# A change to a kernel

A Trainium2 kernel in Tile for eight cores. Each change is traced through the code before it is run; then its result is given, and at the end why.

## The inputs

From the reference program:

~~~python
kernel_name = 'mk_adj_seq_d1_adj_r2_a7f8b7'
~~~

The reference program's inputs, by name, type and shape, before any split over the cores:

~~~text
x: bfloat16 [8, 1024, 256]
adj: bfloat16 [8, 1024, 1024]
L0_gnn_Wq: bfloat16 [256, 256]
L0_gnn_bq: bfloat16 [256]
L0_gnn_Wk: bfloat16 [256, 256]
L0_gnn_bk: bfloat16 [256]
L0_gnn_Wv: bfloat16 [256, 256]
L0_gnn_bv: bfloat16 [256]
L0_gnn_Wo: bfloat16 [256, 256]
L0_gnn_bo: bfloat16 [256]
L0_gnn_gamma: bfloat16 [256]
L0_gnn_beta: bfloat16 [256]
~~~

## The kernel

This version passes the check below.

~~~python
import math
import concourse.bass as bass
from concourse import mybir
from concourse.libnrt import ArmIdentity, PhysicalAddress, get_dma_mask_from_physical
from concourse.masks import make_identity
BF = mybir.dt.bfloat16
F32 = mybir.dt.float32
AF = mybir.ActivationFunctionType
OP = mybir.AluOpType
N, D, H, DK = 1024, 256, 8, 32
NT = N // 128
CH = [(0, 2), (2, 2), (4, 2), (6, 1), (7, 1)]
SCALE = 1.0 / math.sqrt(DK)
LOGICAL = [ArmIdentity(k, n=128).logical for k in range(128)]
def input_shard_spec():
    b = ("core_a", "core_b", "hbm")
    return {"x": (b, None, None), "adj": (b, None, None)}
def kernel(tc, ins, outs):
    nc = tc.nc
    x, adj, out = ins["x"][:, :, :], ins["adj"][:, :, :], outs[0][:, :, :]
    W = {k: ins["L0_gnn_W" + k][:, :] for k in "qkvo"}
    B = {k: ins["L0_gnn_b" + k][:] for k in "qkvo"}
    with (
        tc.tile_pool(name="const", bufs=1) as cp,
        tc.tile_pool(name="work", bufs=8) as wp,
        tc.tile_pool(name="small", bufs=4) as sp,
        tc.tile_pool(name="ps_s", bufs=3, space=bass.MemoryType.PSUM) as ps_s,
        tc.tile_pool(name="ps_o", bufs=1, space=bass.MemoryType.PSUM) as ps_o,
        tc.tile_pool(name="ps_m", bufs=1, space=bass.MemoryType.PSUM) as ps_m,
    ):
        ident = cp.tile([128, 128], BF, name="ident")
        make_identity(nc, ident[:])
        xr = x[0].rearrange("(p t) d -> p t d", t=NT)
        ar = adj[0].rearrange("(p t) k -> p t k", t=NT)
        xs = [cp.tile([128, 2, D], BF, name=f"xs{i}") for i in range(4)]
        wn = {k: cp.tile([128, 2, D], BF, name=f"wn_{k}") for k in "qkvo"}
        adjn = [cp.tile([128, nt, N], BF, name=f"adjn{c}") for c, (_, nt) in enumerate(CH)]
        bqk = cp.tile([4, 128], BF, name="bqk")
        bv2 = cp.tile([2, 128], BF, name="bv2")
        bo = cp.tile([1, D], BF, name="bo")
        gb = cp.tile([128, 2, D], BF, name="gb")
        def load_x(eng, i):
            eng.dma_start(xs[i][:], xr[:, 2 * i : 2 * i + 2, :])
        def load_w(eng, k):
            eng.dma_start(wn[k][:], W[k].rearrange("(a p) d -> p a d", p=128))
        def load_adj(eng, c):
            t0, nt = CH[c]
            eng.dma_start(adjn[c][:], ar[:, t0 : t0 + nt, :])
        load_x(nc.sync, 0)
        nc.scalar.dma_start(wn["k"][:, 0, :], W["k"][0:128, :])
        nc.sync.dma_start(wn["q"][:, 0, :], W["q"][0:128, :])
        nc.scalar.dma_start(bqk[0:2, :], B["q"].rearrange("(g p) -> g p", p=128))
        nc.scalar.dma_start(bqk[2:4, :], B["k"].rearrange("(g p) -> g p", p=128))
        load_x(nc.sync, 1)
        load_x(nc.sync, 2)
        load_x(nc.sync, 3)
        load_w(nc.sync, "v")
        load_adj(nc.sync, 0)
        nc.sync.dma_start(wn["k"][:, 1, :], W["k"][128:256, :])
        nc.sync.dma_start(wn["q"][:, 1, :], W["q"][128:256, :])
        load_adj(nc.sync, 1)
        load_w(nc.sync, "o")
        nc.sync.dma_start(bv2[:], B["v"].rearrange("(g p) -> g p", p=128))
        nc.sync.dma_start(bo[:], B["o"].unsqueeze(0))
        nc.sync.dma_start(gb[:, 0, :], ins["L0_gnn_gamma"][:].unsqueeze(0).to_broadcast([128, D]))
        nc.sync.dma_start(gb[:, 1, :], ins["L0_gnn_beta"][:].unsqueeze(0).to_broadcast([128, D]))
        for c in range(2, len(CH)):
            load_adj(nc.sync, c)
        one = cp.tile([128, 128], BF, name="one")
        nc.vector.memset(one[:], 1.0)
        mhalf = cp.tile([128, 2], F32, name="mhalf")
        nc.vector.memset(mhalf[:], -0.5)
        warm = sp.tile([128, 1], F32, name="warm")
        nc.scalar.activation(warm[:], mhalf[:, 0:1], AF.Exp)
        wT = {k: cp.tile([128, 2, D], BF, name=f"wT_{k}") for k in "qkvo"}
        xT = cp.tile([128, 2, N], BF, name="xT")
        qT = cp.tile([128, 2, N], BF, name="qT")
        kT = cp.tile([128, 2, N], BF, name="kT")
        v_sb = cp.tile([128, NT, H, DK + 1], BF, name="v_sb")
        nc.vector.memset(v_sb[:, :, :, DK : DK + 1], 1.0)
        adjT = [cp.tile([128, NT, nt, 128], BF, name=f"adjT{c}") for c, (_, nt) in enumerate(CH)]
        bT = cp.tile([128, 4], F32, name="bT")
        bvT = cp.tile([128, 2], BF, name="bvT")
        brow = cp.tile([1, D], BF, name="brow")
        onat = [cp.tile([128, nt, 2, 128], BF, name=f"onat{c}") for c, (_, nt) in enumerate(CH)]
        oT = [cp.tile([128, 2, nt * 128], BF, name=f"oT{c}") for c, (_, nt) in enumerate(CH)]
        ysb = [cp.tile([128, nt, D], BF, name=f"ysb{c}") for c, (_, nt) in enumerate(CH)]
        recv = [cp.tile([128, 8, nt * D], BF, name=f"recv{c}") for c, (_, nt) in enumerate(CH)]
        outv = out.rearrange("r (p t) d -> p r t d", t=NT)
        S_, V_ = nc.scalar, nc.vector
        LAST = len(CH) - 1
        fins = {}
        def ps(pool, shape, dt):
            if pool == "s":
                return ps_s.tile(shape, dt, name="s_ps", tag="s")
            if pool == "o":
                return ps_o.tile(shape, dt, name="o_ps", tag="o")
            return ps_m.tile(shape, dt, name="m_ps", tag="m")
        def evict(eng, dst, src, bias=None):
            if eng is nc.scalar:
                if bias is None:
                    nc.scalar.copy(dst, src)
                else:
                    nc.scalar.activation(dst, src, AF.Identity, bias=bias)
            elif bias is None:
                nc.vector.tensor_copy(dst, src)
            else:
                nc.vector.tensor_scalar(dst, src, bias, None, op0=OP.add)
        def w_mm(pt, k, gs):
            for a in range(2):
                for n, g in enumerate(gs):
                    nc.tensor.transpose(
                        pt[:, a, n * 128 : (n + 1) * 128], wn[k][:, g, a * 128 : (a + 1) * 128], ident[:]
                    )
        def x_mm(pt, i):
            for a in range(2):
                for j in range(2):
                    nc.tensor.transpose(
                        pt[:, a, j * 128 : (j + 1) * 128], xs[i][:, j, a * 128 : (a + 1) * 128], ident[:]
                    )
        def proj_mm(pp, k, g, i):
            for a in range(2):
                nc.tensor.matmul(
                    pp, wT[k][:, a, g * 128 : (g + 1) * 128], xT[:, a, i * 256 : (i + 1) * 256], start=(a == 0), stop=(a == 1)
                )
        def w_step(k, pool="m"):
            pt = ps(pool, [128, 2, 256], BF)
            w_mm(pt, k, [0, 1])
            return lambda: evict(V_, wT[k][:], pt[:])
        def wkq1_step():
            pt = ps("m", [128, 2, 2, 128], BF)
            w_mm(pt[:, 0], "k", [1])
            w_mm(pt[:, 1], "q", [1])
            def ev():
                evict(V_, wT["k"][:, :, 128:256], pt[:, 0])
                evict(V_, wT["q"][:, :, 128:256], pt[:, 1])
            return ev
        def p_step(k, g, pairs, pool="m", eng=V_):
            pp = ps(pool, [128, len(pairs) * 256], F32)
            for n, i in enumerate(pairs):
                proj_mm(pp[:, n * 256 : (n + 1) * 256], k, g, i)
            dst = (kT if k == "k" else qT)[:, g, pairs[0] * 256 : (pairs[-1] + 1) * 256]
            col = (2 if k == "k" else 0) + g
            return lambda: evict(eng, dst, pp[:], bias=bT[:, col : col + 1])
        def v_step(i, pool="m"):
            pp = ps(pool, [128, 2, D], F32)
            for j in range(2):
                for a in range(2):
                    nc.tensor.matmul(
                        pp[:, j, :], xT[:, a, (2 * i + j) * 128 : (2 * i + j + 1) * 128], wT["v"][:, a, :],
                        start=(a == 0), stop=(a == 1),
                    )
            return lambda: evict(
                V_, v_sb[:, 2 * i : 2 * i + 2, :, 0:DK], pp[:].rearrange("p t (h d) -> p t h d", h=H)
            )
        def brow_step():
            pt = ps("m", [128, 2], BF)
            nc.tensor.transpose(pt[:], bv2[:], ident[0:2, 0:2])
            nc.vector.tensor_copy(bvT[:], pt[:])
            pb = ps("m", [1, D], F32)
            for a in range(2):
                nc.tensor.matmul(pb[:], bvT[:, a : a + 1], wT["o"][:, a, :], start=(a == 0), stop=False)
            nc.tensor.matmul(pb[:], one[0:1, 0:1], bo[:], start=False, stop=True)
            return lambda: evict(V_, brow[:], pb[:])
        def adj_step(c, hf, pool="m"):
            nt = CH[c][1]
            nj = 8 // nt
            pt = ps(pool, [128, nj, nt, 128], BF)
            src = adjn[c][:].rearrange("p t (k j) -> p t j k", j=NT)
            for j in range(nj):
                for t in range(nt):
                    nc.tensor.transpose(pt[:, j, t, :], src[:, t, hf * nj + j, :], ident[:])
            return lambda: nc.vector.tensor_scalar(
                adjT[c][:, hf * nj : hf * nj + nj, :, :], pt[:], 1e-8, None, op0=OP.max
            )
        def o_step(c, gs, pool="m"):
            nt = CH[c][1]
            pt = ps(pool, [128, len(gs), nt, 128], BF)
            for n, g in enumerate(gs):
                for t in range(nt):
                    nc.tensor.transpose(pt[:, n, t, :], onat[c][:, t, g, :], ident[:])
            return lambda: evict(
                V_, oT[c][:, gs[0] : gs[-1] + 1, :], pt[:].rearrange("p g t q -> p g (t q)")
            )
        pys = {}
        def y_res(c, pool="m"):
            t0, nt = CH[c]
            py = pys[c] = ps(pool, [128, nt, D], F32)
            for t in range(nt):
                tt = t0 + t
                nc.tensor.matmul(py[:, t, :], ident[:], xs[tt // 2][:, tt % 2, :], start=(t == 0), stop=False,
                                 skip_group_check=True)
                nc.tensor.matmul(py[:, t, :], one[0:1, 0:128], brow[:], start=False, stop=False, skip_group_check=True)
        def y_proj(c, gs):
            nt = CH[c][1]
            for t in range(nt):
                for g in gs:
                    nc.tensor.matmul(
                        pys[c][:, t, :], oT[c][:, g, t * 128 : (t + 1) * 128], wT["o"][:, g, :],
                        start=False, stop=(g == 1), skip_group_check=True,
                    )
        lns, pows = {}, {}
        def ln_a(c):
            nt = CH[c][1]
            st = sp.tile([128, nt, 6], F32, name="st")
            lns[c] = st
            for t in range(nt):
                nc.vector.bn_stats(st[:, t, :], pys[c][:, t, :])
        def ln_b(c):
            nt = CH[c][1]
            py, st = pys[c], lns[c]
            mv = sp.tile([128, nt, 2], F32, name="mv")
            rs = sp.tile([128, nt], F32, name="rs")
            z = sp.tile([128, nt, D], F32, name="z")
            for t in range(nt):
                nc.vector.bn_aggr(mv[:, t, :], st[:, t, :])
            nc.vector.tensor_scalar(rs[:], mv[:, :, 1], 1e-5, None, op0=OP.add)
            pows[c] = lambda: nc.gpsimd.tensor_tensor(rs[:], rs[:], mhalf[:, 0:nt], op=OP.pow)
            for t in range(nt):
                nc.vector.scalar_tensor_tensor(
                    z[:, t, :], py[:, t, :], mv[:, t, 0:1], gb[:, 0, :], op0=OP.subtract, op1=OP.mult
                )
            def fin():
                for t in range(nt):
                    nc.vector.scalar_tensor_tensor(
                        ysb[c][:, t, :], z[:, t, :], rs[:, t : t + 1], gb[:, 1, :], op0=OP.mult, op1=OP.add
                    )
            fins[c] = fin
        with tc.collective(
            replica_groups=[list(range(8))], shared_outs=[r[:] for r in recv], sems=len(CH)
        ) as cc:
            def exchange(c):
                t0, nt = CH[c]
                for arm in tc.SwitchCoreId([mybir.EngineType.Pool, mybir.EngineType.SP], n=128):
                    me = arm.logical % 8
                    base = int(arm) // 8 * 8
                    zero = next(PhysicalAddress.from_phys(k) for k in range(base, base + 8) if LOGICAL[k] % 8 == 0)
                    if me:
                        cc.remote_dma(
                            recv[c][:, me, :],
                            ysb[c][:].rearrange("p t d -> p (t d)"),
                            remote_sem=cc.sems[c],
                            pid=zero.pnc,
                            routing_id=zero.rid,
                            dma_engine_mask=get_dma_mask_from_physical(arm.pa.phys, zero.phys),
                        )
                    else:
                        total = sum(
                            bin(get_dma_mask_from_physical(k, zero.phys)).count("1")
                            for k in range(base, base + 8)
                            if k != zero.phys
                        )
                        if c == 0:
                            cc.wait_entry_barrier(synchronizes=[recv[0][:]])
                        cc.wait_inc(cc.sems[c], total, acquire=[recv[c][:]])
                        nc.sync.dma_start(outv[:, 0, t0 : t0 + nt, :], ysb[c][:])
                        nc.sync.dma_start(
                            outv[:, 1:8, t0 : t0 + nt, :],
                            recv[c][:, 1:8, :].rearrange("p r (t d) -> p r t d", t=nt),
                        )
            bats = []
            for c, (t0, nt) in enumerate(CH):
                for g in range(2):
                    nb = 2 * nt
                    bats += [(c, g, i, nb) for i in range(nb)]
            n = len(bats)
            sps, pes, pms, ops = {}, {}, {}, {}
            fill = [None]
            def score(b):
                c, g, i, nb = bats[b]
                t0, nt = CH[c]
                nk = NT // nb
                s = [ps("s", [128, 2, nk, nt * 128], F32) for _ in range(2)]
                for k2 in range(nk):
                    kt = i * nk + k2
                    for h in range(4):
                        r = h * DK
                        nc.tensor.matmul(
                            s[h // 2][:, h % 2, k2, :],
                            kT[r : r + DK, g, kt * 128 : (kt + 1) * 128],
                            qT[r : r + DK, g, t0 * 128 : (t0 + nt) * 128],
                            start=True,
                            stop=True,
                        )
                sps[b] = s
            def soft(b):
                pes[b] = wp.tile([128, 4, 512], BF, name="pe")
                s = sps.pop(b)
                for lo, hi in [(0, 2), (2, 4)] if b < n - 1 else [(0, 2), (2, 3), (3, 4)]:
                    pr = lo // 2
                    nc.scalar.activation(
                        pes[b][:, lo:hi, :],
                        s[pr][:, lo - 2 * pr : hi - 2 * pr].rearrange("p h k q -> p h (k q)"),
                        AF.Exp,
                        scale=SCALE,
                    )
            def mask(b, eng, lo, hi):
                c, g, i, nb = bats[b]
                nt = CH[c][1]
                nk = NT // nb
                if b not in pms:
                    pms[b] = wp.tile([128, 4, nk, nt * 128], BF, name="pm")
                eng.tensor_tensor(
                    pms[b][:, lo:hi].rearrange("p h k q -> p h (k q)"),
                    pes[b][:, lo:hi, :],
                    adjT[c][:, i * nk : (i + 1) * nk, :, :]
                    .rearrange("p k t q -> p (k t q)")
                    .unsqueeze(1)
                    .to_broadcast([128, hi - lo, 512]),
                    op=OP.mult,
                )
            def pv(b):
                c, g, i, nb = bats[b]
                nt = CH[c][1]
                nk = NT // nb
                if i == 0:
                    full = ps("o", [128, 512], F32)
                    ops[c, g] = full[:, 0 : nt * 4 * (DK + 1)].rearrange("p (t h d) -> p t h d", t=nt, h=4)
                    fill[0] = full
                o, pm = ops[c, g], pms[b]
                for h in range(4):
                    for k2 in range(nk):
                        kt = i * nk + k2
                        for t in range(nt):
                            nc.tensor.matmul(
                                o[:, t, h, :],
                                pm[:, h, k2, t * 128 : (t + 1) * 128],
                                v_sb[:, kt, g * 4 + h, :],
                                start=(i == 0 and k2 == 0 and h == 0 and t == 0),
                                stop=(i == nb - 1 and k2 == nk - 1 and h == 3 and t == nt - 1),
                                skip_group_check=True,
                            )
                if 3 < b < n - 2:
                    for _ in range(0):
                        nc.tensor.matmul(
                            fill[0][:, 384:512], ident[:], ident[:], start=False, stop=False, skip_group_check=True
                        )
            def norm(b):
                c, g, i, nb = bats[b]
                nt = CH[c][1]
                if i == nb - 1:
                    o = ops[c, g]
                    rc = sp.tile([128, nt, 4, 1], F32, name="rc")
                    nc.vector.reciprocal(rc[:], o[:, :, :, DK : DK + 1])
                    nc.vector.tensor_tensor(
                        onat[c][:, :, g, :].rearrange("p t (h d) -> p t h d", h=4),
                        o[:, :, :, 0:DK],
                        rc[:].to_broadcast([128, nt, 4, DK]),
                        op=OP.mult,
                    )
            ET = mybir.EngineType
            with tc.manual_schedule(engines={ET.PE, ET.DVE, ET.Activation, ET.Pool}):
                wu = ps("m", [128, 512], F32)
                for _ in range(16):
                    nc.tensor.matmul(wu[:, 0:128], one[:], one[:], start=True, stop=True)
                wk0 = ps("s", [128, 2, 128], BF)
                w_mm(wk0, "k", [0])
                evict(V_, wT["k"][:, :, 0:128], wk0[:])
                x0 = ps("s", [128, 2, 256], BF)
                x_mm(x0, 0)
                evict(S_, xT[:, :, 0:256], x0[:])
                wq0 = ps("s", [128, 2, 128], BF)
                w_mm(wq0, "q", [0])
                evict(V_, wT["q"][:, :, 0:128], wq0[:])
                x1 = ps("o", [128, 2, 256], BF)
                x_mm(x1, 1)
                bp = ps("m", [128, 4], BF)
                nc.tensor.transpose(bp[:], bqk[:], ident[0:4, 0:4])
                nc.vector.tensor_copy(bT[:], bp[:])
                kp = ps("s", [128, 256], F32)
                proj_mm(kp[:], "k", 0, 0)
                qp = ps("s", [128, 256], F32)
                proj_mm(qp[:], "q", 0, 0)
                evict(V_, kT[:, 0, 0:256], kp[:], bias=bT[:, 2:3])
                evict(S_, qT[:, 0, 0:256], qp[:], bias=bT[:, 0:1])
                evict(V_, xT[:, :, 256:512], x1[:])
                x2 = ps("s", [128, 2, 2, 512], BF)
                x_mm(x2[:, 0, :, 0:256], 2)
                x_mm(x2[:, 0, :, 256:512], 3)
                evict(V_, xT[:, :, 512:1024], x2[:, 0, :, 0:512])
                score(0)
                p_step("k", 0, [1])()
                w_mm(x2[:, 1, :, 0:256], "v", [0, 1])
                evict(V_, wT["v"][:], x2[:, 1, :, 0:256])
                A, C = {}, {}
                A[0] = [lambda: p_step("k", 0, [2, 3], "o")]
                C[0] = [lambda: adj_step(0, 0)]
                A[1] = [lambda: v_step(0, "o"), wkq1_step]
                C[1] = [lambda: adj_step(0, 1, "o")]
                A[2] = [lambda: p_step("k", 1, [0, 1]), lambda: p_step("q", 1, [0, 1], "o", S_)]
                C[2] = [lambda: v_step(1)]
                A[3] = [lambda: p_step("k", 1, [2, 3])]
                C[3] = [lambda: v_step(2, "o")]
                A[4] = [lambda: p_step("q", 0, [1])]
                C[4] = [lambda: v_step(3, "o")]
                A[5] = [lambda: adj_step(1, 0)]
                A[6] = [lambda: adj_step(1, 1)]
                A[7] = [lambda: w_step("o")]
                C[7] = [brow_step]
                A[8] = [lambda: p_step("q", 0, [2, 3])]
                C[8] = [lambda: p_step("q", 1, [2, 3])]
                PV = {5: [0, 1], 6: [2, 3], 7: [4, 5]}
                nxt = 6
                for w in range(8, n + 2):
                    PV[w] = []
                    while nxt <= w - 2 and nxt < n and len(PV[w]) < 2:
                        PV[w].append(nxt)
                        nxt += 1
                def put(d, w, f):
                    d.setdefault(w, []).append(f)
                D1, D2, X = {}, {}, {}
                def step2(w, f):
                    put(C, w, lambda: put(D1, w + 1, f()))
                f = 0
                for c, (t0, nt) in enumerate(CH):
                    nb = 2 * nt
                    if c > 1:
                        w = f - (4 if c == LAST else 2)
                        for hf in range(nt):
                            step2(w + hf, lambda c=c, hf=hf: adj_step(c, hf))
                    e = f + 2 * nb + 1
                    if c < LAST:
                        step2(e + 1, lambda c=c: o_step(c, [0, 1]))
                    if c < LAST - 1:
                        put(C, e + 2, lambda c=c: y_res(c))
                        put(C, e + 3, lambda c=c: y_proj(c, [0, 1]))
                        put(D1, e + 4, lambda c=c: ln_a(c))
                        put(D2, e + 4, lambda c=c: ln_b(c))
                        put(X, e + 4, lambda c=c: pows[c]())
                        put(D2, e + 5, lambda c=c: fins[c]())
                        put(X, e + 5, lambda c=c: exchange(c))
                    f += 2 * nb
                p, l = LAST - 1, LAST
                def dmask(b):
                    if b < n - 1:
                        mask(b, nc.vector, 2 if pool2(b) else 1, 4)
                    else:
                        mask(b, nc.vector, 1, 2)
                        mask(b, nc.vector, 2, 3)
                        mask(b, nc.vector, 3, 4)
                def pool2(b):
                    return b < 5 or b < n - 2 and (b % 2 == 0 or b > n - 6)
                for w in range(n):
                    soft(w)
                    if w + 1 < n:
                        score(w + 1)
                    evs = [fn() for fn in A.get(w, [])]
                    for fn in D1.get(w, []):
                        fn()
                    if evs:
                        evs.pop(0)()
                    if w:
                        dmask(w - 1)
                    for e in evs:
                        e()
                    pvs = PV.get(w, [])
                    for b in pvs[:1]:
                        pv(b)
                        norm(b)
                    for fn in D2.get(w, []):
                        fn()
                    for fn in C.get(w, []):
                        e = fn()
                        if e:
                            e()
                    for b in pvs[1:]:
                        pv(b)
                        norm(b)
                    mask(w, nc.gpsimd, 0, 2 if pool2(w) else 1)
                    for fn in X.get(w, []):
                        fn()
                y_res(p, "s")
                y_res(l)
                y_proj(p, [0, 1])
                pv(n - 2)
                dmask(n - 1)
                o_step(l, [0], "s")()
                ln_a(p)
                pv(n - 1)
                y_proj(l, [0])
                ln_b(p)
                pows[p]()
                norm(n - 1)
                o_step(l, [1], "s")()
                y_proj(l, [1])
                fins[p]()
                exchange(p)
                ln_a(l)
                ln_b(l)
                pows[l]()
                fins[l]()
                exchange(l)
~~~

## The check

Each version is built for the chip and then run in the instruction-level simulator with its race detector on. The run must end, and the outputs must be finite and agree with the reference within bounds. A version can fail by a data race, a semaphore race, a deadlock, NaN or inf, wrong values, a read of memory that it has not written, or a refusal by the build. The simulator fills memory that was never written with NaN and refuses most reads of bytes that still belong to an earlier tile. Tile gives a tile its slot at its first write; tiles of one tag take their slots in the order in which the code first writes them, while other ready work may be reordered; a deadlock over slots is found when the kernel is built. The race detector takes semaphore waits and drains, with what follows from them, as order. Queue order serves between TensorE's matmuls and transposes, except in the row-tile case below; on another engine it does not order a compute instruction's write after an earlier compute instruction's read, whatever the distance. It also counts as data races, when nothing orders them, two engines on one PSUM bank and 32-partition quadrant, reads included; two matmuls from different row tiles of one tiling mode into one bank and quadrant; and two Pool instructions in which different Q7 cores both read or both write the same 16 partitions, the cores being counted from each operand's start partition. A wait on an engine's compute instruction covers its earlier compute instructions. Most reads of SBUF or PSUM bytes last written under another tensor's name are refused, padding included.

## Change 1, to the kernel above

~~~diff
--- before.py
+++ after.py
@@ -11,6 +11,7 @@
 NT = N // 128
 CH = [(0, 2), (2, 2), (4, 2), (6, 1), (7, 1)]
 SCALE = 1.0 / math.sqrt(DK)
+SAFE, SHIFT = 30.0, 37.0
 LOGICAL = [ArmIdentity(k, n=128).logical for k in range(128)]
 def input_shard_spec():
     b = ("core_a", "core_b", "hbm")
@@ -34,7 +35,7 @@
         ar = adj[0].rearrange("(p t) k -> p t k", t=NT)
         xs = [cp.tile([128, 2, D], BF, name=f"xs{i}") for i in range(4)]
         wn = {k: cp.tile([128, 2, D], BF, name=f"wn_{k}") for k in "qkvo"}
-        adjn = [cp.tile([128, nt, N], BF, name=f"adjn{c}") for c, (_, nt) in enumerate(CH)]
+        adjn = cp.tile([128, NT, N], BF, name="adjn")
         bqk = cp.tile([4, 128], BF, name="bqk")
         bv2 = cp.tile([2, 128], BF, name="bv2")
         bo = cp.tile([1, D], BF, name="bo")
@@ -45,7 +46,7 @@
             eng.dma_start(wn[k][:], W[k].rearrange("(a p) d -> p a d", p=128))
         def load_adj(eng, c):
             t0, nt = CH[c]
-            eng.dma_start(adjn[c][:], ar[:, t0 : t0 + nt, :])
+            eng.dma_start(adjn[:, t0 : t0 + nt, :], ar[:, t0 : t0 + nt, :])
         load_x(nc.sync, 0)
         nc.scalar.dma_start(wn["k"][:, 0, :], W["k"][0:128, :])
         nc.sync.dma_start(wn["q"][:, 0, :], W["q"][0:128, :])
@@ -70,6 +71,12 @@
         nc.vector.memset(one[:], 1.0)
         mhalf = cp.tile([128, 2], F32, name="mhalf")
         nc.vector.memset(mhalf[:], -0.5)
+        shift = cp.tile([128, 1], F32, name="shift")
+        nc.vector.memset(shift[:], -SHIFT)
+        heads = cp.tile([128, 4], BF, name="heads")
+        nc.vector.memset(heads[:], 0.0)
+        for h in range(4):
+            nc.vector.memset(heads[h * DK : (h + 1) * DK, h : h + 1], 1.0)
         warm = sp.tile([128, 1], F32, name="warm")
         nc.scalar.activation(warm[:], mhalf[:, 0:1], AF.Exp)
         wT = {k: cp.tile([128, 2, D], BF, name=f"wT_{k}") for k in "qkvo"}
@@ -82,11 +89,16 @@
         bT = cp.tile([128, 4], F32, name="bT")
         bvT = cp.tile([128, 2], BF, name="bvT")
         brow = cp.tile([1, D], BF, name="brow")
-        onat = [cp.tile([128, nt, 2, 128], BF, name=f"onat{c}") for c, (_, nt) in enumerate(CH)]
+        onat = [cp.tile([128, 2, nt, 2, 128], BF, name=f"onat{c}") for c, (_, nt) in enumerate(CH)]
         oT = [cp.tile([128, 2, nt * 128], BF, name=f"oT{c}") for c, (_, nt) in enumerate(CH)]
+        sq = cp.tile([128, 2, N], BF, name="sq")
+        mx = cp.tile([128, 2], BF, name="mx")
+        safe = cp.tile([1, 1], mybir.dt.int32, name="safe")
         ysb = [cp.tile([128, nt, D], BF, name=f"ysb{c}") for c, (_, nt) in enumerate(CH)]
         recv = [cp.tile([128, 8, nt * D], BF, name=f"recv{c}") for c, (_, nt) in enumerate(CH)]
         outv = out.rearrange("r (p t) d -> p r t d", t=NT)
+        ET = mybir.EngineType
+        ENGS = [ET.PE, ET.DVE, ET.Activation, ET.Pool, ET.SP]
         S_, V_ = nc.scalar, nc.vector
         LAST = len(CH) - 1
         fins = {}
@@ -166,7 +178,8 @@
             nt = CH[c][1]
             nj = 8 // nt
             pt = ps(pool, [128, nj, nt, 128], BF)
-            src = adjn[c][:].rearrange("p t (k j) -> p t j k", j=NT)
+            t0 = CH[c][0]
+            src = adjn[:, t0 : t0 + nt, :].rearrange("p t (k j) -> p t j k", j=NT)
             for j in range(nj):
                 for t in range(nt):
                     nc.tensor.transpose(pt[:, j, t, :], src[:, t, hf * nj + j, :], ident[:])
@@ -178,10 +191,91 @@
             pt = ps(pool, [128, len(gs), nt, 128], BF)
             for n, g in enumerate(gs):
                 for t in range(nt):
-                    nc.tensor.transpose(pt[:, n, t, :], onat[c][:, t, g, :], ident[:])
+                    nc.tensor.transpose(pt[:, n, t, :], onat[c][:, bass.ds(ok[0], 1), t, g, :].squeeze(1), ident[:])
             return lambda: evict(
                 V_, oT[c][:, gs[0] : gs[-1] + 1, :], pt[:].rearrange("p g t q -> p g (t q)")
             )
+        ok = [None]
+        def sq_step(k):
+            src = qT if k == "q" else kT
+            nc.vector.tensor_tensor(sq[:], src[:], src[:], op=OP.mult)
+        def norm_step(k):
+            pn = ps("m", [128, 2, NT, 4], F32)
+            for g in range(2):
+                for t in range(NT):
+                    nc.tensor.matmul(
+                        pn[:, g, t, :], sq[:, g, t * 128 : (t + 1) * 128], heads[:], start=True, stop=True
+                    )
+            j = "qk".index(k)
+            return lambda: nc.vector.tensor_reduce(
+                mx[:, j : j + 1], pn[:].rearrange("p g t h -> p (g t h)"), axis=mybir.AxisListType.X, op=OP.max
+            )
+        def flag_step():
+            pf = ps("m", [1, 2, 128], F32)
+            for j in range(2):
+                nc.tensor.matmul(pf[:, j, :], mx[:, j : j + 1], ident[:], start=True, stop=True)
+            def ev():
+                m2 = sp.tile([1, 2], F32, name="m2")
+                nc.vector.tensor_reduce(m2[:], pf[:], axis=mybir.AxisListType.X, op=OP.max)
+                pr = sp.tile([1, 1], F32, name="pr")
+                nc.vector.tensor_tensor(pr[:], m2[:, 0:1], m2[:, 1:2], op=OP.mult)
+                nc.vector.tensor_scalar(safe[:], pr[:], (SAFE / SCALE) ** 2, None, op0=OP.is_le)
+            return ev
+        def guarded():
+            ok[0] = nc.values_load(safe[0:1, 0:1], engines=ENGS, min_val=0, max_val=1,
+                                   skip_runtime_bounds_check_because="is_le gives 0 or 1")
+            with tc.If(ok[0] == 0):
+                true_max()
+        def true_max():
+            la = cp.tile([128, N], F32, name="la")
+            lg = cp.tile([128, N], F32, name="lg")
+            qc = cp.tile([128, 2, 128], BF, name="qc")
+            pq = cp.tile([128, NT, 128], BF, name="pq")
+            pqT = cp.tile([128, NT, 128], BF, name="pqT")
+            st = cp.tile([128, 4], F32, name="sm")
+            res = cp.tile([128, NT, D], BF, name="res")
+            with tc.For_i(0, NT, 1) as t:
+                nc.vector.tensor_scalar(
+                    la[:].rearrange("p (j k) -> p j k", j=NT),
+                    adjn[:, bass.ds(t, 1), :].squeeze(1).rearrange("p (k j) -> p j k", j=NT),
+                    1e-8, None, op0=OP.max,
+                )
+                nc.scalar.activation(la[:], la[:], AF.Ln)
+                nc.vector.tensor_copy(qc[:], qT[:, :, bass.ds(t * 128, 128)])
+                for h in range(H):
+                    g, r = h // 4, h % 4 * DK
+                    for hf in range(2):
+                        sc = ps("m", [128, 512], F32)
+                        nc.tensor.matmul(
+                            sc[:], qc[r : r + DK, g, :],
+                            kT[r : r + DK, g, hf * 512 : (hf + 1) * 512], start=True, stop=True,
+                        )
+                        nc.vector.scalar_tensor_tensor(
+                            lg[:, hf * 512 : (hf + 1) * 512], sc[:], SCALE, la[:, hf * 512 : (hf + 1) * 512],
+                            op0=OP.mult, op1=OP.add,
+                        )
+                    nc.vector.tensor_reduce(st[:, 0:1], lg[:], axis=mybir.AxisListType.X, op=OP.max)
+                    nc.vector.tensor_scalar(st[:, 1:2], st[:, 0:1], -1.0, None, op0=OP.mult)
+                    nc.scalar.activation(
+                        pq[:].rearrange("p j k -> p (j k)"), lg[:], AF.Exp, bias=st[:, 1:2], accum_out=st[:, 2:3]
+                    )
+                    nc.vector.reciprocal(st[:, 3:4], st[:, 2:3])
+                    pt = ps("m", [128, NT, 128], BF)
+                    for j in range(NT):
+                        nc.tensor.transpose(pt[:, j, :], pq[:, j, :], ident[:])
+                    nc.vector.tensor_copy(pqT[:], pt[:])
+                    po = ps("m", [128, DK], F32)
+                    for j in range(NT):
+                        nc.tensor.matmul(
+                            po[:], pqT[:, j, :], v_sb[:, j, h, 0:DK], start=(j == 0), stop=(j == NT - 1)
+                        )
+                    nc.vector.tensor_scalar(
+                        res[:, bass.ds(t, 1), h * DK : (h + 1) * DK].squeeze(1), po[:], st[:, 3:4], None, op0=OP.mult
+                    )
+            for c, (t0, nt) in enumerate(CH):
+                nc.vector.tensor_copy(
+                    onat[c][:, 0].rearrange("p t g d -> p t (g d)"), res[:, t0 : t0 + nt, :]
+                )
         pys = {}
         def y_res(c, pool="m"):
             t0, nt = CH[c]
@@ -292,6 +386,7 @@
                         pes[b][:, lo:hi, :],
                         s[pr][:, lo - 2 * pr : hi - 2 * pr].rearrange("p h k q -> p h (k q)"),
                         AF.Exp,
+                        bias=shift[:],
                         scale=SCALE,
                     )
             def mask(b, eng, lo, hi):
@@ -343,12 +438,11 @@
                     rc = sp.tile([128, nt, 4, 1], F32, name="rc")
                     nc.vector.reciprocal(rc[:], o[:, :, :, DK : DK + 1])
                     nc.vector.tensor_tensor(
-                        onat[c][:, :, g, :].rearrange("p t (h d) -> p t h d", h=4),
+                        onat[c][:, 1, :, g, :].rearrange("p t (h d) -> p t h d", h=4),
                         o[:, :, :, 0:DK],
                         rc[:].to_broadcast([128, nt, 4, DK]),
                         op=OP.mult,
                     )
-            ET = mybir.EngineType
             with tc.manual_schedule(engines={ET.PE, ET.DVE, ET.Activation, ET.Pool}):
                 wu = ps("m", [128, 512], F32)
                 for _ in range(16):
@@ -411,14 +505,21 @@
                 D1, D2, X = {}, {}, {}
                 def step2(w, f):
                     put(C, w, lambda: put(D1, w + 1, f()))
+                put(D2, 4, lambda: sq_step("k"))
+                step2(6, lambda: norm_step("k"))
+                put(D2, 8, lambda: sq_step("q"))
+                step2(9, lambda: norm_step("q"))
+                step2(10, flag_step)
                 f = 0
                 for c, (t0, nt) in enumerate(CH):
                     nb = 2 * nt
                     if c > 1:
-                        w = f - (4 if c == LAST else 2)
+                        w = f - (5 if c == 2 else 4 if c == LAST else 2)
                         for hf in range(nt):
                             step2(w + hf, lambda c=c, hf=hf: adj_step(c, hf))
                     e = f + 2 * nb + 1
+                    if c == 0:
+                        e = 12
                     if c < LAST:
                         step2(e + 1, lambda c=c: o_step(c, [0, 1]))
                     if c < LAST - 1:
@@ -441,6 +542,8 @@
                 def pool2(b):
                     return b < 5 or b < n - 2 and (b % 2 == 0 or b > n - 6)
                 for w in range(n):
+                    if w == 12:
+                        guarded()
                     soft(w)
                     if w + 1 < n:
                         score(w + 1)
~~~

### Trace

1. The diff, hunk by hunk:
 - `SAFE, SHIFT` are constants.
 - Five `adjn` tiles become one `[128, NT, N]` tile, and `load_adj` writes slices of it.
 - New const tiles `shift`, `heads`, `sq`, `mx`, `safe`. `onat[c]` gains a leading dim of 2.
 - `ET` moves up and `ENGS` is added.
 - `adj_step` reads slices of `adjn`. `o_step` reads `onat` at a register index.
 - `sq_step`, `norm_step`, `flag_step`, `guarded` and `true_max` are new. They use PSUM tag "m" (one slot) and new const tiles.
 - `soft` takes `bias=shift[:]`. `norm` writes half 1 of `onat`.
 - Schedule: norms and flag at windows 4 to 11; adj steps of chunk 2 at `f - 5`; `e = 12` for chunk 0; `guarded()` at the head of window 12.

2. SBUF space, bytes per partition.
 Const: ident 256, xs 4096, wn 4096, adjn 16384, bqk/bv2/bo 1024, gb 1024, one 256, wT 4096, xT/qT/kT 12288, v_sb 4224, adjT 16384, onat 8192, oT 4096, ysb 4096, recv 32768, sq 4096, brow 512, la and lg 8192, qc 512, pq and pqT 4096, res 4096. These come to 134784.
 Eight tiny tiles padded to 32 add 256.
 Work: two tags of 8 × 4096 = 65536. Small: z 4 × 2048 = 8192, the rest about 1024.
 The total is 209792 against about 208 KiB, so about 3,000 bytes remain. PSUM: "s" 3 × 2 banks, "o" 1, "m" 1, eight in all; the largest new "m" tile, `pt` `[128, 8, 128]` BF, is 2048 bytes. Space closes.

3. Is the shift numerically sound? Logits bounded by 30 give exponents from -67 to -7. e^-67 is about 8e-30, and times 1e-8 about 8e-38, above the smallest normal value near 1.2e-38. The factor e^-37 cancels through the ones column of `v_sb` and `reciprocal`. `shift` is written by a memset before any `soft`. This closes.

4. Do the operands of the flag path exist and fit? `heads` is zeroed whole, then set at partitions 0, 32, 64 and 96.
 `sq_step("k")` sits in D2[4]. The last piece of kT, group 1 pairs 2 and 3, is evicted by A[3]. `sq_step("q")` sits in D2[8], but D2 runs before C: `C[8] = [lambda: p_step("q", 1, [2, 3])]` comes after D2 of window 8. Is the last quarter of qT read unwritten?

5. In window 8 the order is A, D1, `evs.pop(0)`, dmask, the first pv, D2, then C. The first definition of C[8] evicts qT[:, 1, 512:1024] on DVE after `sq_step("q")` reads `src[:]`, which is all of qT. A[8] writes qT[:, 0, 512:1024] earlier in the window, and A[2] and A[4] wrote group 1's first half and group 0's second quarter. So at D2[8] the bytes qT[:, 1, 512:1024] have no earlier writer. That is a read of never-written SBUF, in trace order, by DVE.
 Could the list be different? `put(D2, 8, ...)` appends to D2, and C[8] is set by the literal with nothing moving it. `p_step("q", 1, [0, 1])` covers only columns 0 to 511. The read is therefore certain if the kernel reaches the simulator.

6. Slot "m" around the k norm: `step2(6, norm_step("k"))` writes `pn` in C[6] and reduces it in D1[7]. A[7] `w_step("o")` is traced before D1[7] and takes the same slot. PE's transposes wait for DVE's reduce. DVE has the reduce before the eviction of `w_step`, and the reduce needs only earlier PE work. There is no cycle; this closes.

7. Windows 9 to 11: q norm C[9] to D1[10], flag C[10] to D1[11]. `safe` is thus written before window 12, and `values_load` at its head follows. Chunk 2 then: f is 0, 8, 16 for chunks 0, 1, 2, so `w = f - (5 if c == 2 ...)` is 11. `adj_step(2, 0)` goes to C[11] and its eviction to D1[12], by `put(D1, w + 1, f())`.

8. Where does `guarded()` stand? `if w == 12: guarded()` precedes `soft(12)` and so D1[12]. When it is traced, the "m" slot holds `pt` of `adj_step(2, 0)`, written by PE in window 11, with its only reader, the DVE `tensor_scalar` to `adjT[2]`, traced after the If.
 Inside the If the first PSUM tile is `sc = ps("m", [128, 512], F32)`, first written by a matmul. `ps_m` has `bufs=1`, so that matmul needs `pt` released.

9. Can the eviction run first? DVE is in `manual_schedule(engines={ET.PE, ET.DVE, ...})`, so its instructions keep code order: the If's DVE part, then the eviction. The If is one unit that outside instructions do not enter.
 Inside it, DVE's `scalar_tensor_tensor` reads `sc`, which PE cannot write before the release. The release waits for the eviction, and the eviction waits for the If on DVE. This is a cycle, unlike step 6, where the reader preceded the new tile's consumer on DVE. Whether the If is taken at run time does not matter, since slots are settled at build.

10. Remaining places. `onat` at index `ok[0]` is read from window 13 on, after `values_load`; half 1 of chunk 0 is written by `norm`, half 0 by the If. After window 12, `adj_step(2, 1)` runs C[12] to D1[13], `o_step(0)` C[13] to D1[14], and `y_res(0)` holds "m" from C[14] to D2[16], with no further "m" step in between. These close.

11. Ranking. The slot cycle of steps 8 and 9 is met while the kernel is built. The unwritten quarter of qT in step 5 would be met only in the simulator, so it comes second. The forecast is a deadlock over the single "m" slot: `pt` of `adj_step(2, 0)` is held across `guarded()`, whose `sc` needs it.

Verdict before the run: it deadlocks (chance of passing: 3 in 100).

### Result

The version deadlocked.

~~~text
concourse.bass_interp.DeadlockException: Deadlock detected!
Tile m_ps_857 (needed by I-834, BassTileConditionalBlock from kernel.py::227) is waiting for a slot of tag 'm' of pool 'ps_m' (bufs=1); all of that tag's slots are held by m_ps_816.
If the tiles on a line above must be live at the same time, raise bufs= for their tag or give some of them another tag.
Core 0, ins I-1103, InstActivation from kernel.py::385 deadlocked waiting for instruction I-834, BassTileConditionalBlock from kernel.py::227 to start in instruction I-1103
Core 0, ins I-1104, InstActivation from kernel.py::385 deadlocked waiting for instruction I-1103, InstActivation from kernel.py::385 to start in instruction I-1104
Core 0, ins I-1107, InstMatmult from kernel.py::372 deadlocked waiting for instruction I-834, BassTileConditionalBlock from kernel.py::227 to start in instruction I-1107
Core 0, ins I-1108, InstMatmult from kernel.py::372 deadlocked waiting for instruction I-1107, InstMatmult from kernel.py::372 to start in instruction I-1108
Core 0, ins I-1109, InstMatmult from kernel.py::372 deadlocked waiting for instruction I-1107, InstMatmult from kernel.py::372 to start in instruction I-1109
Core 0, ins I-1111, InstMatmult from kernel.py::372 deadlocked waiting for instruction I-1110, 
~~~

## Trying a fix

Steps 8 and 9 found it: m_ps_816, the holder, is `pt` of `adj_step(2, 0)`; m_ps_857, needed by I-834, is likely the first `sc`. Chunk 2's steps must start after `guarded()`, with chunk 0's tail one window later. Step 5's early `sq_step("q")` needs mending too.

~~~diff
--- before.py
+++ after.py
@@ -508,5 +508,5 @@
                 put(D2, 4, lambda: sq_step("k"))
                 step2(6, lambda: norm_step("k"))
-                put(D2, 8, lambda: sq_step("q"))
+                put(D2, 9, lambda: sq_step("q"))
                 step2(9, lambda: norm_step("q"))
                 step2(10, flag_step)
@@ -515,10 +515,10 @@
                     nb = 2 * nt
                     if c > 1:
-                        w = f - (5 if c == 2 else 4 if c == LAST else 2)
+                        w = f - (4 if c in (2, LAST) else 2)
                         for hf in range(nt):
                             step2(w + hf, lambda c=c, hf=hf: adj_step(c, hf))
                     e = f + 2 * nb + 1
                     if c == 0:
-                        e = 12
+                        e = 13
                     if c < LAST:
                         step2(e + 1, lambda c=c: o_step(c, [0, 1]))
~~~

Slot "m" is free at `guarded()`. Then the adj steps run C[12] to D1[13] and C[13] to D1[14], before `mask(16)`; `o_step` runs C[14] to D1[15], and `y_res` holds "m" from C[15] to D2[17]. Chunk 1 needs it at C[18]. `sq_step("q")` at D2[9] follows C[8] and precedes the norm in C[9]. Space is unchanged. The risk left is the conditional itself, with its loop and register index, which no run has reached yet. Chance of passing: 72 in 100.

The patched version passed the check.

The pass confirms that the slot cycle is gone and that no other fault shows; the patched version was not run on a chip. The patch cures the fault. It gives up chunk 2's transposes ahead of `guarded()` and delays chunk 0's tail by one window. "Chunk 2's steps must start after `guarded()`" is too strong: calling `guarded()` between D1 and C of window 12 would also free the slot. The slot does not force the later tail either: with `e = 12`, `o_step` and `adj_step(2, 1)` would both stand in C[13], and D1[14] would evict the first before the second, as in step 6. No hunk was tested alone.

## Why change 1 failed

A conditional block is ordered as one unit, and `manual_schedule` keeps DVE in code order, so a reader traced after the block cannot free a slot that the block needs. The one slot is in the code and the message; release after the last access is Tile's rule. Before the change no block that allocates from tag "m" stood between a tile of that tag and its eviction; the core switch of `exchange(0)` in X[14] did stand between `adj_step(2, 0)` in C[14] and its eviction in D1[15], but it needs no such slot. The second fault's rule: bytes need a writer before a whole-tile read.

On a chip. The build stops while the instructions are being ordered, so no program exists and nothing reaches a chip.

On a chip. The build stops while the instructions are being ordered, so no program exists and nothing reaches a chip.

The trace in hindsight. Steps 8 and 9 decided it, and they hold. The SBUF sum of step 2 recounts to 209792 bytes, leaving about 3,000.

The second fault of step 5 holds in the code, but it was not run, because the build stopped first. The patched version does not have it: the square is in D2[9], after C[8] and still ahead of `norm_step("q")` in C[9]. The result settles the doubt of step 9 whether ordering can move the eviction ahead of the block: it cannot.

To carry over. When a conditional block that allocates from a one-buffer tag is placed into a manually ordered schedule, check that every earlier tile of that tag has its last reader written before the block. When work is spread over windows, compare each whole-tile read with the phase order inside the window that writes its last piece.
